# A change to a kernel

A Trainium2 kernel in raw Bass. Each change is traced through the code before it is run; then its result is given, and at the end why.

## The inputs

From the reference program:

~~~python
kernel_name = 'mk_perceiver_d2_seqx_r4_3bd6bf'
~~~

The reference program's inputs, by name, type and shape:

~~~text
x: float32 [1, 128, 256]
ctx_1024: float32 [1, 12544, 256]
mask_BxS2_bk0: bool [1, 12544]
L0_xattn_Wq: float32 [256, 1024]
L0_xattn_Wkv: float32 [256, 2048]
L0_xattn_Wo: float32 [1024, 256]
L0_xattn_bo: float32 [256]
L0_attn_alpha: float32 []
L0_attn_Wq: float32 [256, 256]
L0_attn_bq: float32 [256]
L0_attn_Wk: float32 [256, 256]
L0_attn_bk: float32 [256]
L0_attn_Wv: float32 [256, 256]
L0_attn_bv: float32 [256]
L0_attn_W_o: float32 [16, 16, 16]
L0_attn_Wfc: float32 [256, 256]
L0_attn_bfc: float32 [256]
L0_ffn_Wg: float32 [256, 8]
L0_ffn_bg: float32 [8]
L0_ffn_W1: float32 [8, 256, 512]
L0_ffn_b1: float32 [8, 512]
L0_ffn_W2: float32 [8, 512, 256]
L0_ffn_b2: float32 [8, 256]
L1_xattn_W: float32 [256, 256]
L1_xattn_b: float32 [256]
L1_attn_W_xproj: float32 [256, 96]
L1_attn_W_dt: float32 [64, 256]
L1_attn_b_dt: float32 [256]
L1_attn_A_log: float32 [256, 16]
L1_attn_D: float32 [256]
L1_ffn_gate_w: float32 [32, 256]
L1_ffn_gate_bias: float32 [32]
L1_ffn_expert_gate: float32 [32, 128, 256]
L1_ffn_expert_up: float32 [32, 128, 256]
L1_ffn_expert_down: float32 [32, 256, 128]
L1_ffn_shared_gate: float32 [256, 256]
L1_ffn_shared_up: float32 [256, 256]
L1_ffn_shared_down: float32 [256, 256]
~~~

## The kernel

This version passes the check below. Parts that the changes do not touch are left out, as marked.

~~~python
from contextlib import ExitStack
import concourse.bass as bass
from concourse import mybir
F32 = mybir.dt.float32
F32R = mybir.dt.float32r
BF16 = mybir.dt.bfloat16
I32 = mybir.dt.int32
U8 = mybir.dt.uint8
ALU = mybir.AluOpType
ACT = mybir.ActivationFunctionType
AX_X = mybir.AxisListType.X
P = 128
D = 256
KT = D // P
EPS = 1e-5
BIG = 1e30
NT = 7
CK = NT * P
HK = CK // 2
H0, DH0 = 16, 64
H1, DH1 = 16, 16
HPT = P // DH1
# ... lines 23 to 25 left out
EA = E1 + NS1
GR, TG, TE = 4, 2, 8
NST, DTR = 16, 64
def build(nc, t, out):
    with ExitStack() as top:
        def sb(name, shape, dt=F32, ctx=top):
            return ctx.enter_context(nc.sbuf_tensor(name, shape, dt))
        ps = top.enter_context(nc.psum_tensor("ps", [P, 8, 512], F32))
        named = {}
        def sem(name):
            if name not in named:
                named[name] = top.enter_context(nc.semaphore(name))
            return named[name]
        count = {}
        def link(eng, ins, name):
            count[name] = count.get(name, 0) + 1
            ins.then_inc(sem(name), 1)
            eng.wait_ge(sem(name), count[name])
        v = {}
        def keep(name, shape, dt=F32):
            v[name] = sb(name, shape, dt)
            return v[name]
# ... lines 48 to 70 left out
        def norm_vector(dve, n):
            if n > 0:
                dve.wait_ge(sem("res_ready"), n)
            link(dve, nc.vector.bn_stats(st6[:, :], res[:, :]), "norm_chain")
            link(dve, nc.vector.bn_aggr(mv[:, :], st6[:, :]), "norm_chain")
            nc.vector.tensor_scalar(vare[:, :], mv[:, 1:2], EPS, None, ALU.add).then_inc(sem("var_ready"), 1)
            dve.wait_ge(sem("rstd_ready"), n + 1)
            nc.vector.tensor_scalar(xn[:, :], res[:, :], mv[:, 0:1], rstd[:, 0:1], ALU.subtract,
                                    ALU.mult).then_inc(sem("xn_ready"), 1)
            dve.wait_ge(sem("xn_turned"), n + 1)
            nc.vector.tensor_copy(xnT[:, :, :], ps[:, 7, 0:D].rearrange("p (k q) -> p k q", k=KT)).then_inc(
                sem("xnT_ready"), 1)
        def norm_pool(pool, n):
            pool.wait_ge(sem("var_ready"), n + 1)
            nc.gpsimd.tensor_tensor(rstd[:, :], vare[:, :], minus_half[:, :], ALU.pow).then_inc(sem("rstd_ready"), 1)
        def norm_tensor(pe, n):
            pe.wait_ge(sem("xn_ready"), n + 1)
            for k in range(KT):
                mm = nc.tensor.transpose(ps[:, 7, k * P:(k + 1) * P], xn[:, k * P:(k + 1) * P], ident[:, :])
            mm.then_inc(sem("xn_turned"), 1)
            pe.wait_ge(sem("xnT_ready"), n + 1)
# ... lines 92 to 125 left out
def finish(nc, sem, res, out, stages):
    with nc.Block() as block:
        @block.sync
        def _(sp):
            sp.wait_ge(sem("res_ready"), stages)
            sp.dma_start(out[:, :], res[:, :]).then_inc(sem("out_stored"), 16)
            sp.wait_ge(sem("out_stored"), 16)
def q_ps(ps):
    return ps[:, 0:2, :].rearrange("p b (m q) -> p (b m) q", q=P)
def stage_context(nc, t, sb, sem, link, ps, norms, v):
# ... lines 136 to 139 left out
    AHEAD = 4
    RING = 2
    HG = 8
    SCALE = DH0 ** -0.5
    W = H0 * DH0
    WG = HG * DH0
    PAIRS = H0 // 2
    V_AT = (0, 1, 2, 3, 4, 5, 7)
    v_steps = [u for u in range(steps - HG) if u % HG in V_AT]
    with ExitStack() as keep:
        U = sb("U", [P, H0, P], F32, keep)
# ... lines 151 to 179 left out
        V = [V0, sb("V1", [P, NT, HG, P], F32R, keep)]
        S = [ps[:, 2 * i:2 * i + 2, 0:HK] for i in range(2)]
# ... lines 182 to 187 left out
        def piece_bank(p):
            return 4 + p % 4 if p < AHEAD else 7
        def first_bank(i):
            return (5, 6, 7, 6, 7, 6, 7)[i]
        def piece_of(p):
            return (p // 2) % RING, slice((p % 2) * HK, (p % 2 + 1) * HK)
        def v_high(g, i):
            return V[g % 2][:, i, :, 0:DH0]
        def v_low(g, i):
            return V[g % 2][:, i, :, DH0:P]
        def by_head(x):
            return x.rearrange("p (h c) -> p h c", c=DH0)
        with nc.Block() as block:
# ... lines 201 to 225 left out
                def split_context(c):
                    b = c % 2
                    pool.wait_ge(sem("rawT_in"), 16 * (c + 1))
                    if c >= 2:
                        pool.wait_ge(sem("piece_done"), H0 * (c - 1))
                    nc.gpsimd.tensor_copy(cTh[b][:, :, :], raw[:, :, :]).then_inc(sem("cT_split"), 1)
                    pool.wait_ge(sem("cT_split"), 2 * c + 1)
                    nc.gpsimd.tensor_tensor(cTl[b][:, :, :], raw[:, :, :], cTh[b][:, :, :].bitcast(F32),
                                            ALU.subtract).then_inc(sem("cT_split"), 1)
                def split_value_weight(part, n):
                    pool.wait_ge(sem("wv_in"), 16 * n)
                    link(pool, nc.gpsimd.tensor_copy(wvh[:, :, part], wv[:, :, part]), "pool_chain")
                    nc.gpsimd.tensor_tensor(wvl[:, :, part], wv[:, :, part], wvh[:, :, part].bitcast(F32),
                                            ALU.subtract).then_inc(sem("wv_split"), 1)
                def split_values(j):
                    g, i = j // NT + 1, j % NT
                    pool.wait_ge(sem("vraw_ready"), j + 1)
                    if g == 1:
                        pool.wait_ge(sem("q_done"), 1)
                        pool.wait_ge(sem("wk_split"), 4)
                    else:
                        pool.wait_ge(sem("pv_done"), HG * (g - 1))
                    link(pool, nc.gpsimd.tensor_copy(v_high(g, i), by_head(Vraw[:, j % 2, :])), "pool_chain")
                    nc.gpsimd.tensor_tensor(v_low(g, i), by_head(Vraw[:, j % 2, :]), v_high(g, i).bitcast(F32),
                                            ALU.subtract).then_inc(sem("v_split"), 1)
# ... lines 251 to 287 left out
                def high_parts(p):
                    act.wait_ge(sem("piece_done"), p + 1)
                    if p // 2 >= RING:
                        act.wait_ge(sem("scores_done"), p // 2 - RING + 1)
                    slot, cols = piece_of(p)
                    nc.scalar.copy(Kh[:, slot, cols], ps[:, piece_bank(p), 0:HK]).then_inc(sem("kh_ready"), 1)
                def exp_step(u):
                    par, h, b = (u // H0) % 2, u % H0, u % 8
                    act.wait_ge(sem("max_done"), u + 1)
                    if u >= 8:
                        act.wait_ge(sem("u_added"), u - 7)
                    nc.scalar.activation(al[:, b:b + 1], nm[:, 1 - par, h:h + 1], ACT.Exp,
                                         bias=nm[:, par, h:h + 1], scale=-1.0)
                    nc.scalar.activation(prob[:, :, :], S[u % 2], ACT.Exp, bias=nm[:, par, h:h + 1],
                                         scale=1.0, accum_out=rs[:, b:b + 1]).then_inc(sem("exp_done"), 1)
# ... lines 303 to 330 left out
            def _(dve):
# ... lines 332 to 336 left out
                def split_key_weight(part, n):
                    dve.wait_ge(sem("wk_in"), 16 * n)
                    nc.vector.tensor_copy(wkh[:, :, part], wk[:, :, part]).then_inc(sem("wk_split"), 1)
                    dve.wait_ge(sem("wk_split"), 2 * n - 1)
                    nc.vector.tensor_tensor(wkl[:, :, part], wk[:, :, part], wkh[:, :, part].bitcast(F32),
                                            ALU.subtract).then_inc(sem("wk_split"), 1)
                def low_parts(p):
                    dve.wait_ge(sem("kh_ready"), p + 1)
                    slot, cols = piece_of(p)
                    nc.vector.tensor_tensor(Kl[:, slot, cols], ps[:, piece_bank(p), 0:HK], Kh[:, slot, cols].bitcast(F32),
                                            ALU.subtract).then_inc(sem("kl_ready"), 1)
                def max_step(u):
                    par, h = (u // H0) % 2, u % H0
                    dve.wait_ge(sem("max_done"), u)
                    dve.wait_ge(sem("scores_done"), u // 2 + 1)
                    nc.vector.tensor_reduce(nmx[:, :], S[u % 2], mybir.AxisListType.XY, ALU.max,
                                            negate=True).then_inc(sem("chunk_max"), 1)
                    dve.wait_ge(sem("chunk_max"), u + 1)
                    nc.vector.tensor_scalar(nm[:, par, h:h + 1], nmx[:, :], nm[:, 1 - par, h:h + 1], None,
                                            ALU.min).then_inc(sem("max_done"), 1)
                def add_parts(u):
                    dve.wait_ge(sem("pv_done"), u + 1)
                    nc.vector.tensor_reduce(osb[:, :], OT_ps.rearrange("p (a q) -> p q a", a=2), AX_X,
                                            ALU.add).then_inc(sem("o_added"), 1)
                def update_sums(u):
                    h, b = u % H0, u % 8
                    dve.wait_ge(sem("p_turned"), u + 3)
                    nc.vector.scalar_tensor_tensor(U[:, h, :], U[:, h, :], al[:, b:b + 1], O_ps,
                                                   ALU.mult, ALU.add).then_inc(sem("u_added"), 1)
                def scale_sums(m):
                    h = 2 * m
                    dve.wait_ge(sem("u_added"), steps - H0 + h + 2)
                    nc.vector.reciprocal(rden[:, h:h + 2], den[:, h:h + 2])
                    link(dve, nc.vector.tensor_tensor(U[:, h:h + 2, 0:DH0], U[:, h:h + 2, 0:DH0], U[:, h:h + 2, DH0:P],
                                                      ALU.add), "post_chain")
                    nc.vector.tensor_tensor(U[:, h, :].rearrange("p (s c) -> p s c", s=2), U[:, h:h + 2, 0:DH0],
                                            rden[:, h:h + 2].unsqueeze(2).broadcast_to([P, 2, DH0]),
                                            ALU.mult).then_inc(sem("U_scaled"), 1)
# ... lines 375 to 438 left out
                def values(g, i, bank):
                    c, n = g // 2, 0
                    cols = (left, right)[g % 2]
                    for x, w in ((cTh[c % 2], wvh), (cTl[c % 2], wvh), (cTh[c % 2], wvl)):
                        for k in range(KT):
                            mm = nc.tensor.matmul(ps[:, bank, :], x[:, k, i * P:(i + 1) * P], w[:, k, cols],
                                                  start=(n == 0), stop=(n == 3 * KT - 1))
                            n += 1
                    mm.then_inc(sem("v_done"), 1)
                def scores(pair):
                    m, slot = pair % PAIRS, pair % RING
                    for half in range(2):
                        keys, n = slice(half * HK, (half + 1) * HK), 0
                        for w, x in ((qh, Kh), (qh, Kl), (ql, Kh)):
                            for s in range(2):
                                mm = nc.tensor.matmul(S[s][:, half, :], w[halves[s], m, :], x[halves[s], slot, keys],
                                                      start=(n == 0), stop=(n == 2))
                            n += 1
                    mm.then_inc(sem("scores_done"), 1)
                def turn_sums(u):
                    pe.wait_ge(sem("o_added"), u + 1)
                    return nc.tensor.transpose(O_ps, osb[:, :], ident[:, :])
# ... lines 461 to 475 left out
                def turn_heads(pairs, bank):
                    pe.wait_ge(sem("U_scaled"), pairs[-1] + 1)
                    for i, m in enumerate(pairs):
                        mm = nc.tensor.transpose(ps[:, bank, i * P:(i + 1) * P], U[:, 2 * m, :], ident[:, :])
                    mm.then_inc(sem("heads_turned"), 1)
                def project(pairs):
                    for m in pairs:
                        mm = nc.tensor.matmul(ps[:, 0, 0:D], oT[:, m, :], wo[:, m, :], start=False,
                                              stop=(m == PAIRS - 1))
                    return mm
# ... lines 486 to 564 left out
def stage_mix1(nc, t, sb, sem, link, ps, norms, v):
# ... lines 566 to 568 left out
    FACTOR = 2.5
    EB = 4
    blocks = [range(e, min(e + EB, EA)) for e in range(0, EA, EB)]
    with ExitStack() as own:
# ... lines 573 to 583 left out
        PAD = E1 // 2
# ... lines 585 to 591 left out
        def y_of(n, j):
            return ps[:, 4 + 2 * (n % 2) + j // 2, (j % 2) * D:(j % 2 + 1) * D]
        with nc.Block() as block:
            @block.vector
            def _(dve):
# ... lines 597 to 599 left out
                def gated(n):
                    b, w = n % 2, len(blocks[n]) * P
                    dve.wait_ge(sem("gate_ready"), n + 1)
                    if n >= 2:
                        dve.wait_ge(sem("y5_part"), EB // 2 * (n - 1))
                    nc.vector.tensor_tensor(act_[b][:, :, :].rearrange("p e q -> p (e q)")[:, 0:w], gate[b][:, 0:w],
                                            ps[:, 2 + b, 0:w], ALU.mult).then_inc(sem("act_ready"), 1)
# ... lines 607 to 610 left out
                for k in range(GR):
                    ins = nc.vector.max(best[:, k, :], ch[:, k * 8:(k + 1) * 8])
                link(dve, ins, "mix1_chain")
                link(dve, nc.vector.tensor_tensor(gs[:, :], best[:, :, 0], best[:, :, 1], ALU.add), "mix1_chain")
# ... lines 615 to 619 left out
                gated(0)
                link(dve, nc.vector.max(top[:, :], ch[:, :]), "mix1_chain")
                link(dve, nc.vector.tensor_scalar(run[0][:, PAD:], ch[:, :], top[:, TE - 1:TE], None, ALU.is_equal), "mix1_chain")
                link(dve, nc.vector.tensor_scalar(over[:, :], ch[:, :], top[:, TE - 1:TE], None, ALU.is_gt), "mix1_chain")
# ... lines 624 to 643 left out
                def add(n):
                    for j, e in enumerate(blocks[n]):
                        if j % 2 == 0:
                            dve.wait_ge(sem("y5_part"), e // 2 + 1)
                        y, w = y_of(n, j), comb[:, e:e + 1]
                        if e == 1:
                            ins = nc.vector.tensor_scalar(acc[1], y, w, None, ALU.mult)
                        else:
                            if e > 1:
                                dve.wait_ge(sem("y5_added"), e - 1)
                            ins = nc.vector.scalar_tensor_tensor(acc[e % 2], y, w, acc[e % 2], ALU.mult, ALU.add)
                        ins.then_inc(sem("y5_added"), 1)
# ... lines 656 to 662 left out
            def _(pool):
                norm_pool(pool, 5)
            @block.scalar
            def _(act):
                act.wait_ge(sem("logits1_done"), 1)
                nc.scalar.activation(sc[:, :], ps[:, 6, 0:E1], ACT.Exp, scale=-1.0).then_inc(sem("logits1_exp"), 1)
                def silu(n):
                    b, w = n % 2, len(blocks[n]) * F1
                    act.wait_ge(sem("gu_done"), n + 1)
                    if n >= 2:
                        act.wait_ge(sem("act_ready"), n - 1)
                    nc.scalar.activation(gate[b][:, 0:w], ps[:, b, 0:w], ACT.Silu).then_inc(sem("gate_ready"), 1)
                for n in range(len(blocks)):
                    silu(n)
# ... lines 677 to 684 left out
                def gate_up(n):
                    if n >= 2:
                        pe.wait_ge(sem("act_ready"), n - 1)
                    for bank, m in ((n % 2, wg), (2 + n % 2, wu)):
                        for j, e in enumerate(blocks[n]):
                            for k in range(KT):
                                mm = nc.tensor.matmul(ps[:, bank, j * P:(j + 1) * P], m[:, k, e * F1:(e + 1) * F1],
                                                      xnT[:, k, :], start=(k == 0), stop=(k == KT - 1))
                    mm.then_inc(sem("gu_done"), 1)
                def down(n):
                    pe.wait_ge(sem("act_ready"), n + 1)
                    if n >= 2:
                        pe.wait_ge(sem("y5_added"), EB * (n - 1))
                    for j, e in enumerate(blocks[n]):
                        mm = nc.tensor.matmul(y_of(n, j), act_[n % 2][:, j, :], wd[:, e, :], start=True, stop=True)
                        if j % 2 == 1:
                            mm.then_inc(sem("y5_part"), 1)
# ... lines 702 to 707 left out
def stage_scan(nc, t, sb, sem, link, ps, norms, v):
    norm_vector, norm_pool, norm_tensor = norms
    res, xn, xnT, ones, tri = v["res"], v["xn"], v["xnT"], v["ones"], v["tri"]
    LOG_EPS, CLAMP = -7.0, 20.0
    BD = 64
    NB = D // BD
    W = BD * NST
    with ExitStack() as own:
# ... lines 716 to 728 left out
        R = [sb(f"e_R{i}", [P, W], F32, own) for i in range(2)]
        inv = [sb(f"e_inv{i}", [P, W], F32, own) for i in range(2)]
        g = [sb(f"e_g{i}", [P, W], F32, own) for i in range(2)]
        def cn(x):
            return x.rearrange("p (c n) -> p c n", n=NST)
        def over_states(x):
            return x.unsqueeze(2).broadcast_to([P, BD, NST])
        def over_channels(x):
            return x.unsqueeze(1).broadcast_to([P, BD, NST])
        def bank2(n):
            return ps[:, n:n + 2, :].rearrange("p b n -> p (b n)")
        with nc.Block() as block:
            @block.sync
            def _(sp):
                sp.dma_start(ea[:, :], t["alog"].partition_broadcast(P)).then_inc(sem("alog_in"), 16)
                sp.dma_start(v["wg"][:, :, :], t["wg1"]).then_inc(sem("mix1_in"), 16)
                sp.dma_start(v["wu"][:, :, :], t["wu1"]).then_inc(sem("mix1_in"), 16)
                sp.dma_start(v["wd"][:, :, :], t["wd1"]).then_inc(sem("wd_in"), 16)
# ... lines 747 to 749 left out
                def inputs(n):
                    b, cols = n % 2, slice(n * BD, (n + 1) * BD)
                    if n >= 2:
                        pool.wait_ge(sem("sum_done"), n - 1)
                    nc.gpsimd.tensor_tensor(cn(g[b][:, :]), over_states(dx[:, cols]), over_channels(bc[:, 0:NST]),
                                            ALU.mult).then_inc(sem("g_ready"), 1)
# ... lines 756 to 771 left out
            def _(act):
                act.wait_ge(sem("absz_ready"), 1)
                nc.scalar.activation(u[:, :], u[:, :], ACT.Exp, scale=-1.0).then_inc(sem("u_ready"), 1)
                act.wait_ge(sem("alog_in"), 16)
                nc.scalar.activation(ea[:, :], ea[:, :], ACT.Exp).then_inc(sem("ea_done"), 1)
                for n in range(NB):
                    b = n % 2
                    act.wait_ge(sem("neg_ready"), n + 1)
                    nc.scalar.activation(inv[b][:, :], inv[b][:, :], ACT.Exp).then_inc(sem("inv_ready"), 1)
                    if n >= 2:
                        act.wait_ge(sem("y4_ready"), n - 1)
                    nc.scalar.activation(R[b][:, :], bank2(2 * b), ACT.Exp).then_inc(sem("R_ready"), 1)
            @block.vector
            def _(dve):
# ... lines 786 to 790 left out
                link(dve, nc.vector.tensor_copy(z[:, :], ps[:, 6, 0:D]), "scan_chain")
                nc.vector.scalar_tensor_tensor(u[:, :], z[:, :], -1.0, z[:, :], ALU.mult, ALU.max).then_inc(sem("absz_ready"), 1)
                nc.vector.tensor_scalar(pos[:, :], z[:, :], 0.0, None, ALU.max)
                dve.wait_ge(sem("u_ready"), 1)
                steps = 0
                def halved(op):
                    nonlocal steps
                    for cols in (slice(0, D // 2), slice(D // 2, D)):
                        if steps >= 2:
                            dve.wait_ge(sem("softplus_steps"), steps - 1)
                        op(cols).then_inc(sem("softplus_steps"), 1)
                        steps += 1
# ... lines 803 to 814 left out
                def decay(n):
                    if n < 2:
                        link(dve, nc.vector.tensor_tensor(cn(la[n][:, :]), over_states(delta[:, n * BD:(n + 1) * BD]),
                                                          cn(ea[:, n * W:(n + 1) * W]), ALU.mult), "scan_chain")
                    else:
                        dve.wait_ge(sem("la_product"), n - 1)
                    nc.vector.tensor_scalar(la[n][:, :], la[n][:, :], -1.0, LOG_EPS, ALU.mult, ALU.max).then_inc(sem("la_ready"), 1)
                def inputs(n):
                    b = n % 2
                    dve.wait_ge(sem("logR_done"), n + 1)
                    if n >= 2:
                        dve.wait_ge(sem("gi_ready"), n - 1)
                    nc.vector.tensor_scalar(inv[b][:, :], bank2(2 * b), -1.0, CLAMP, ALU.mult, ALU.min).then_inc(sem("neg_ready"), 1)
                def weighted(n):
                    b = n % 2
                    dve.wait_ge(sem("g_ready"), n + 1)
                    dve.wait_ge(sem("inv_ready"), n + 1)
                    nc.vector.tensor_tensor(g[b][:, :], g[b][:, :], inv[b][:, :], ALU.mult).then_inc(sem("gi_ready"), 1)
                def outputs(n):
                    b = n % 2
                    dve.wait_ge(sem("sum_done"), n + 1)
                    dve.wait_ge(sem("CR_ready"), n + 1)
                    link(dve, nc.vector.tensor_tensor(la[n][:, :], bank2(4 + 2 * b), R[b][:, :], ALU.mult), "scan_chain")
                    nc.vector.tensor_reduce(y[:, n * BD:(n + 1) * BD], cn(la[n][:, :]), AX_X, ALU.add).then_inc(sem("y4_ready"), 1)
                    dve.wait_ge(sem("y4_ready"), n + 1)
# ... lines 840 to 847 left out
                        decay(n + 2)
                    if n >= 2:
                        outputs(n - 2)
                    weighted(n)
                outputs(NB - 2)
                outputs(NB - 1)
                nc.vector.tensor_tensor(res[:, :], res[:, :], y[:, :], ALU.add).then_inc(sem("res_ready"), 1)
            @block.tensor
            def _(pe):
                norm_tensor(pe, 4)
                pe.wait_ge(sem("late_in"), 96)
                for k in range(KT):
                    mm = nc.tensor.matmul(ps[0:DTR, 4, 0:P], v["wxp"][:, k, 0:DTR], xnT[:, k, :], start=(k == 0), stop=(k == KT - 1))
                for k in range(KT):
                    mm = nc.tensor.matmul(ps[:, 5, 0:2 * NST], xnT[:, k, :], v["wxp"][:, k, DTR:DTR + 2 * NST],
                                          start=(k == 0), stop=(k == KT - 1))
                mm.then_inc(sem("dt_done"), 1)
                nc.tensor.matmul(ps[:, 6, 0:D], ones[0:1, :], v["bdt"][:, :], start=True, stop=False)
                pe.wait_ge(sem("dtT_ready"), 1)
                nc.tensor.matmul(ps[:, 6, 0:D], dtT[:, :], v["wdt"][:, :], start=False, stop=True).then_inc(sem("z_done"), 1)
                pe.wait_ge(sem("bc_ready"), 1)
                pe.wait_ge(sem("absz_ready"), 1)
                def log_R(n):
                    pe.wait_ge(sem("la_ready"), n + 1)
                    if n >= 2:
                        pe.wait_ge(sem("R_ready"), n - 1)
                        pe.wait_ge(sem("neg_ready"), n - 1)
                    for k in range(2):
                        mm = nc.tensor.matmul(ps[:, 2 * (n % 2) + k, :], tri[:, :], la[n][:, k * 512:(k + 1) * 512],
                                              start=True, stop=True)
                    mm.then_inc(sem("logR_done"), 1)
                def sums(n):
                    pe.wait_ge(sem("gi_ready"), n + 1)
                    if n >= 2:
                        pe.wait_ge(sem("y4_ready"), n - 1)
                    for k in range(2):
                        mm = nc.tensor.matmul(ps[:, 4 + 2 * (n % 2) + k, :], tri[:, :], g[n % 2][:, k * 512:(k + 1) * 512],
                                              start=True, stop=True)
                    mm.then_inc(sem("sum_done"), 1)
                log_R(0)
                log_R(1)
                for n in range(NB):
                    sums(n)
                    if n + 2 < NB:
                        log_R(n + 2)
def stage_relu_context(nc, t, sb, sem, link, ps, norms, v):
    norm_vector, norm_pool, norm_tensor = norms
    res, xnT, ident, wx, bx = v["res"], v["xnT"], v["ident"], v["wx"], v["bx"]
    chunks = t["ctxT"].shape[0]
    KG = 2 * KT
    NG = (NT + 1) // 2
    groups = KG * chunks
    early, split = v["early_groups"], v["early_splits"]
    ahead = v["groups_ahead"]
    done = [max(early, ahead)]
    for c in range(chunks):
        left = chunks - 1 - c
        share = -(-(groups - done[-1]) // left) if left > 0 else 0
        done.append(done[-1] + share)
    def first_use(C):
        return next((c for c in range(chunks) if done[c + 1] > KG * C), None)
    to_split = {c: [C for C in range(chunks) if KG * C >= done[0] and max(first_use(C) - 1, 0) == c]
                for c in range(chunks)}
    with ExitStack() as own:
        raw, cTh, cTl, kT = v["d_raw"], v["d_cTh"], v["d_cTl"], v["d_kT"]
        wxh, wxl = v["d_wxh"], v["d_wxl"]
        ring = len(kT)
        mrow = [sb(f"d_mrow{i}", [P, CK], U8, own) for i in range(2)]
        qT = sb("d_qT", [P, KT, P], F32, own)
        qh = sb("d_qh", [P, KT, P], F32R, own)
        ql = sb("d_ql", [P, KT, P], F32R, own)
        kTh = sb("d_kTh", [P, KT, CK], F32R, own)
        kTl = sb("d_kTl", [P, KT, CK], F32R, own)
        kNh = [sb(f"d_kNh{i}", [P, NT, D], F32R, own) for i in range(2)]
        kNl = [sb(f"d_kNl{i}", [P, NT, D], F32R, own) for i in range(2)]
        Sm = sb("d_Sm", [P, 2, HK], F32, own)
        prob = sb("d_prob", [P, 2, HK], F32, own)
        pTh = sb("d_pTh", [P, CK], F32R, own)
        pTl = sb("d_pTl", [P, CK], F32R, own)
        U = sb("d_U", [P, D], F32, own)
        den = sb("d_den", [P, 1], F32, own)
        rden = sb("d_rden", [P, 1], F32, own)
        nm = sb("d_nm", [P, 2], F32, own)
        nmx = sb("d_nmx", [P, 1], F32, own)
        al = sb("d_al", [P, 2], F32, own)
        rs = sb("d_rs", [P, 2], F32, own)
        S = ps[:, 2:4, 0:HK]
        O = ps[:, 6, 0:D]
        KB = [7, 4, 5, 7]
        PG = [range(0, 4), range(4, NT)]
        def part(x, g):
            return x[:, g // 2, (g % 2) * HK:(g % 2 + 1) * HK]
        def tiles_of(n):
            return slice(2 * n, min(2 * n + 2, NT))
        def rows_of(x, n):
            return x[:, tiles_of(n), :].rearrange("p a d -> p (a d)")
        def turned_cols(n):
            return slice(PG[n][0] * P, (PG[n][-1] + 1) * P)
        with nc.Block() as block:
            @block.sync
            def _(sp):
                def load_mask(c):
                    if c >= 2:
                        sp.wait_ge(sem("dmasked"), c - 1)
                    sp.dma_start(mrow[c % 2][:, :], t["mask"][c].partition_broadcast(P)).then_inc(
                        sem(f"dmask_in{c % 2}"), 16)
                load_mask(0)
                load_mask(1)
                masks = 2
                for C in range(v["early_loads"], chunks):
                    if C >= 2:
                        sp.wait_ge(sem("dcTl_ready"), C - 1)
                    sp.dma_start(raw[C % 2][:, :, :], t["ctxT"][C]).then_inc(sem(f"dctx_in{C % 2}"), 16)
                    if C >= 2 and masks < C - 1:
                        load_mask(masks)
                        masks += 1
                for c in range(masks, chunks):
                    load_mask(c)
            @block.gpsimd
            def _(pool):
                def split_low(C):
                    pool.wait_ge(sem("dcTh_ready"), C + 1)
                    nc.gpsimd.tensor_tensor(cTl[C % 2][:, :, :], raw[C % 2][:, :, :], cTh[C % 2][:, :, :].bitcast(F32),
                                            ALU.subtract).then_inc(sem("dcTl_ready"), 1)
                def keys_low(c, g):
                    pool.wait_ge(sem("dkTh_ready"), KG * c + g + 1)
                    nc.gpsimd.tensor_tensor(part(kTl, g), part(kT[c % ring], g), part(kTh, g).bitcast(F32),
                                            ALU.subtract).then_inc(sem("dkTl_ready"), 1)
                norm_pool(pool, 3)
                for C in range(split, (done[0] + KG - 1) // KG):
                    split_low(C)
                for g in range(KG):
                    keys_low(0, g)
                for c in range(chunks):
                    if c == 0:
                        for C in to_split[0]:
                            split_low(C)
                    if c + 1 < chunks:
                        for g in range(KG):
                            keys_low(c + 1, g)
                    for C in to_split[c]:
                        if c > 0:
                            split_low(C)
            @block.scalar
            def _(act):
                def keys(G):
                    C, g = G // KG, G % KG
                    act.wait_ge(sem("dk_done"), G + 1)
                    if C >= ring:
                        act.wait_ge(sem("dk_turned"), NG * (C - ring + 1))
                        act.wait_ge(sem("dkTl_ready"), KG * (C - ring + 1))
                    nc.scalar.activation(part(kT[C % ring], g), ps[:, G % 2, 0:HK], ACT.Relu, bias=bx[:, g // 2:g // 2 + 1],
                                         scale=1.0).then_inc(sem("dkT_ready"), 1)
                def split_high(C):
                    act.wait_ge(sem(f"dctx_in{C % 2}"), 16 * (C // 2 + 1))
                    if C >= 2:
                        act.wait_ge(sem("dk_done"), KG * (C - 1))
                    nc.scalar.copy(cTh[C % 2][:, :, :], raw[C % 2][:, :, :]).then_inc(sem("dcTh_ready"), 1)
                def rows_high(c, n):
                    act.wait_ge(sem("dk_turned"), NG * c + n + 1)
                    dst = rows_of(kNh[c % 2], n)
                    nc.scalar.copy(dst, ps[:, KB[n], 0:dst.shape[1]]).then_inc(sem("dkNh_ready"), 1)
                def exp_step(c):
                    b = c % 2
                    act.wait_ge(sem("dmax_done"), c + 1)
                    act.wait_ge(sem("du_free"), c + 1)
                    nc.scalar.activation(al[:, b:b + 1], nm[:, 1 - b:2 - b], ACT.Exp, bias=nm[:, b:b + 1], scale=-1.0)
                    nc.scalar.activation(prob[:, :, :], Sm[:, :, :], ACT.Exp, bias=nm[:, b:b + 1], scale=1.0,
                                         accum_out=rs[:, b:b + 1]).then_inc(sem("dexp_done"), 1)
                act.wait_ge(sem("wx_in"), 32)
                for C in range(split, (done[0] + KG - 1) // KG):
                    split_high(C)
                before = min(early + 2, done[0])
                for G in range(early, before):
                    keys(G)
                act.wait_ge(sem("dq_done"), 1)
                for m in range(KT):
                    nc.scalar.activation(qT[:, m, :], ps[:, 6, m * P:(m + 1) * P], ACT.Relu, bias=bx[:, m:m + 1],
                                         scale=1.0).then_inc(sem("dq_ready"), 1)
                for G in range(before, done[0]):
                    keys(G)
                for C in to_split[0]:
                    split_high(C)
                for n in range(NG):
                    rows_high(0, n)
                exp_step(0)
                for c in range(chunks):
                    for G in range(done[c], done[c + 1]):
                        keys(G)
                    if c > 0:
                        for C in to_split[c]:
                            split_high(C)
                    for n in range(2):
                        act.wait_ge(sem("dp_turned"), 2 * c + n + 1)
                        nc.scalar.copy(pTh[:, turned_cols(n)], ps[:, 4 + n, 0:len(PG[n]) * P]).then_inc(sem("dpTh_ready"), 1)
                    if c + 1 < chunks:
                        for n in range(NG):
                            rows_high(c + 1, n)
                        exp_step(c + 1)
            @block.vector
            def _(dve):
                norm_vector(dve, 3)
                nc.vector.memset(U[:, :], 0.0)
                nc.vector.memset(den[:, :], 0.0)
                nc.vector.memset(nm[:, :], BIG).then_inc(sem("du_free"), 1)
                dve.wait_ge(sem("dq_ready"), KT)
                link(dve, nc.vector.tensor_copy(qh[:, :, :], qT[:, :, :]), "relu_chain")
                nc.vector.tensor_tensor(ql[:, :, :], qT[:, :, :], qh[:, :, :].bitcast(F32),
                                        ALU.subtract).then_inc(sem("dq_split"), 1)
                def keys_high(c):
                    if c >= 1:
                        dve.wait_ge(sem("ds_done"), c)
                    for g in range(KG):
                        dve.wait_ge(sem("dkT_ready"), KG * c + g + 1)
                        nc.vector.tensor_copy(part(kTh, g), part(kT[c % ring], g)).then_inc(sem("dkTh_ready"), 1)
                def rows_low(c, n):
                    dve.wait_ge(sem("dkNh_ready"), NG * c + n + 1)
                    hi = rows_of(kNh[c % 2], n).bitcast(F32)
                    nc.vector.tensor_tensor(rows_of(kNl[c % 2], n), ps[:, KB[n], 0:hi.shape[1]], hi,
                                            ALU.subtract).then_inc(sem("dkNl_ready"), 1)
                def masked_max(c):
                    b = c % 2
                    dve.wait_ge(sem(f"dmask_in{b}"), 16 * (c // 2 + 1))
                    dve.wait_ge(sem("ds_done"), c + 1)
                    if c >= 1:
                        dve.wait_ge(sem("dexp_done"), c)
                    nc.vector.scalar_tensor_tensor(Sm[:, :, :], mrow[b][:, :].rearrange("p (a n) -> p a n", a=2), -BIG, S,
                                                   ALU.mult, ALU.add).then_inc(sem("dmasked"), 1)
                    dve.wait_ge(sem("dmasked"), c + 1)
                    nc.vector.tensor_reduce(nmx[:, :], Sm[:, :, :], mybir.AxisListType.XY, ALU.max,
                                            negate=True).then_inc(sem("dchunk_max"), 1)
                    dve.wait_ge(sem("dchunk_max"), c + 1)
                    nc.vector.tensor_scalar(nm[:, b:b + 1], nmx[:, :], nm[:, 1 - b:2 - b], None,
                                            ALU.min).then_inc(sem("dmax_done"), 1)
                keys_high(0)
                for n in range(NG):
                    rows_low(0, n)
                masked_max(0)
                for c in range(chunks):
                    b = c % 2
                    if c + 1 < chunks:
                        keys_high(c + 1)
                    for n in range(2):
                        dve.wait_ge(sem("dpTh_ready"), 2 * c + n + 1)
                        nc.vector.tensor_tensor(pTl[:, turned_cols(n)], ps[:, 4 + n, 0:len(PG[n]) * P],
                                                pTh[:, turned_cols(n)].bitcast(F32), ALU.subtract).then_inc(sem("dpTl_ready"), 1)
                    if c + 1 < chunks:
                        rows_low(c + 1, 0)
                        masked_max(c + 1)
                        for n in range(1, NG):
                            rows_low(c + 1, n)
                    dve.wait_ge(sem("dexp_done"), c + 1)
                    nc.vector.tensor_scalar(den[:, :], den[:, :], al[:, b:b + 1], rs[:, b:b + 1],
                                            ALU.mult, ALU.add)
                    dve.wait_ge(sem("dpv_done"), c + 1)
                    nc.vector.scalar_tensor_tensor(U[:, :], U[:, :], al[:, b:b + 1], O,
                                                   ALU.mult, ALU.add).then_inc(sem("du_free"), 1)
                dve.wait_ge(sem("du_free"), chunks + 1)
                link(dve, nc.vector.reciprocal(rden[:, :], den[:, :]), "relu_chain")
                nc.vector.scalar_tensor_tensor(res[:, :], U[:, :], rden[:, 0:1], res[:, :], ALU.mult,
                                               ALU.add).then_inc(sem("res_ready"), 1)
            @block.tensor
            def _(pe):
                def turn_keys(c, n):
                    pe.wait_ge(sem("dkT_ready"), KG * (c + 1))
                    for a, tile in enumerate(range(NT)[tiles_of(n)]):
                        for m in range(KT):
                            mm = nc.tensor.transpose(ps[:, KB[n], a * D + m * P:a * D + (m + 1) * P],
                                                     kT[c % ring][:, m, tile * P:(tile + 1) * P], ident[:, :])
                    mm.then_inc(sem("dk_turned"), 1)
                def scores(c):
                    halves = [slice(half * HK, (half + 1) * HK) for half in range(2)]
                    if c >= 1:
                        pe.wait_ge(sem("dmasked"), c)
                    for half, cols in enumerate(halves):
                        pe.wait_ge(sem("dkTh_ready"), KG * c + half + 3)
                        for q in (qh, ql):
                            for k in range(KT):
                                nc.tensor.matmul(S[:, half, :], q[:, k, :], kTh[:, k, cols],
                                                 start=(q is qh and k == 0), stop=False)
                    for half, cols in enumerate(halves):
                        pe.wait_ge(sem("dkTl_ready"), KG * c + half + 3)
                        for k in range(KT):
                            mm = nc.tensor.matmul(S[:, half, :], qh[:, k, :], kTl[:, k, cols], start=False,
                                                  stop=(k == KT - 1))
                    mm.then_inc(sem("ds_done"), 1)
                def weighted_sum(c):
                    b, n = c % 2, 0
                    pe.wait_ge(sem("du_free"), c + 1)
                    pe.wait_ge(sem("dkNl_ready"), NG * (c + 1))
                    pe.wait_ge(sem("dpTl_ready"), 2 * c + 2)
                    for p, x in ((pTh, kNh[b]), (pTh, kNl[b]), (pTl, kNh[b])):
                        for k in range(NT):
                            mm = nc.tensor.matmul(O, p[:, k * P:(k + 1) * P], x[:, k, :], start=(n == 0), stop=(n == 3 * NT - 1))
                            n += 1
                    mm.then_inc(sem("dpv_done"), 1)
                pe.wait_ge(sem("wx_split"), 1)
                before = min(early + 2, done[0])
                for G in range(early, before):
                    relu_keys(nc, pe, sem, v, G, ps[:, G % 2, 0:HK])
                norm_tensor(pe, 3)
                pe.wait_ge(sem("wx_in"), 32)
                for m in range(KT):
                    for k in range(KT):
                        mm = nc.tensor.matmul(ps[:, 6, m * P:(m + 1) * P], wx[:, k, m * P:(m + 1) * P],
                                              xnT[:, k, :], start=(k == 0), stop=(k == KT - 1))
                mm.then_inc(sem("dq_done"), 1)
                for G in range(before, done[0]):
                    relu_keys(nc, pe, sem, v, G, ps[:, G % 2, 0:HK])
                for n in range(NG):
                    if n == 3:
                        pe.wait_ge(sem("dkNl_ready"), 1)
                    turn_keys(0, n)
                pe.wait_ge(sem("dq_split"), 1)
                scores(0)
                for c in range(chunks):
                    for G in range(done[c], done[c + 1]):
                        relu_keys(nc, pe, sem, v, G, ps[:, G % 2, 0:HK])
                    pe.wait_ge(sem("dexp_done"), c + 1)
                    for n, tiles in enumerate(PG):
                        pe.wait_ge(sem("dkNl_ready"), NG * c + 2 + n)
                        for k in tiles:
                            mm = nc.tensor.transpose(ps[:, 4 + n, (k - tiles[0]) * P:(k - tiles[0] + 1) * P],
                                                     prob[:, :, :].rearrange("p a n -> p (a n)")[:, k * P:(k + 1) * P],
                                                     ident[:, :])
                        mm.then_inc(sem("dp_turned"), 1)
                    if c + 1 < chunks:
                        pe.wait_ge(sem("dkNl_ready"), NG * (c + 1))
                        turn_keys(c + 1, 0)
                        scores(c + 1)
                        for n in range(1, 3):
                            pe.wait_ge(sem("dpTl_ready"), 2 * c + n)
                            turn_keys(c + 1, n)
                        pe.wait_ge(sem("dkNl_ready"), NG * (c + 1) + 1)
                        turn_keys(c + 1, 3)
                    weighted_sum(c)
def relu_keys(nc, pe, sem, v, G, bank):
    KG = 2 * KT
    C, g, n = G // KG, G % KG, 0
    m, cols = g // 2, slice((g % 2) * HK, (g % 2 + 1) * HK)
    cTh, cTl = v["d_cTh"][C % 2], v["d_cTl"][C % 2]
    if G >= 2:
        pe.wait_ge(sem("dkT_ready"), G - 1)
    pe.wait_ge(sem("dcTl_ready"), C + 1)
    for w, c in ((v["d_wxh"], cTh), (v["d_wxl"], cTh), (v["d_wxh"], cTl)):
        for k in range(KT):
            mm = nc.tensor.matmul(bank, w[:, k, m * P:(m + 1) * P], c[:, k, cols], start=(n == 0), stop=(n == 3 * KT - 1))
            n += 1
    mm.then_inc(sem("dk_done"), 1)
def rank_select(nc, dve, link, name, val, n, k, wins, ties, rank, sel, below):
    by_i = val.unsqueeze(2).broadcast_to([P, n, n])
    by_j = val.unsqueeze(1).broadcast_to([P, n, n])
    nc.vector.tensor_tensor(wins, by_j, by_i, ALU.is_gt)
    link(dve, nc.vector.tensor_tensor(ties, by_j, by_i, ALU.is_equal), name)
    link(dve, nc.vector.tensor_tensor(ties, ties, below[:, 0:n, 0:n], ALU.mult), name)
    link(dve, nc.vector.tensor_tensor(wins, wins, ties, ALU.add), name)
    link(dve, nc.vector.tensor_reduce(rank, wins, AX_X, ALU.add), name)
    link(dve, nc.vector.tensor_scalar(sel, rank, float(k), None, ALU.is_lt), name)
def stage_mix0(nc, t, sb, sem, link, ps, norms, v):
    norm_vector, norm_pool, norm_tensor = norms
    res, xnT, ident = v["res"], v["xnT"], v["ident"]
    w1, w2, b1 = v["w1"], v["w2"], v["b1"]
    FT = F0 // P
    with ExitStack() as own:
        hT = [sb(f"c_hT{i}", [P, FT, P], F32, own) for i in range(2)]
        acc = [res[:, :], sb("c_acc", [P, D], F32, own)[:, :]]
        lg = sb("c_lg", [P, E0], F32, own)
        ex = sb("c_ex", [P, E0], F32, own)
        sel = sb("c_sel", [P, E0], F32, own)
        rank = sb("c_rank", [P, E0], F32, own)
        comb = sb("c_comb", [P, E0], F32, own)
        one = sb("c_one", [P, 4], F32, own)
        wins = sb("c_wins", [P, E0, E0], F32, own)
        ties = sb("c_ties", [P, E0, E0], F32, own)
        combT = sb("c_combT", [E0, P], F32, own)
        with nc.Block() as block:
            @block.gpsimd
            def _(pool):
                norm_pool(pool, 2)
                pool.wait_ge(sem("wx_in"), 32)
                nc.gpsimd.tensor_copy(v["d_wxh"][:, :, :], v["wx"][:, :, :]).then_inc(sem("wxh_ready"), 1)
                pool.wait_ge(sem("wxh_ready"), 1)
                nc.gpsimd.tensor_tensor(v["d_wxl"][:, :, :], v["wx"][:, :, :], v["d_wxh"][:, :, :].bitcast(F32),
                                        ALU.subtract).then_inc(sem("wx_split"), 1)
                pool.wait_ge(sem("dctx_in0"), 16)
                nc.gpsimd.tensor_copy(v["d_cTh"][0][:, :, :], v["d_raw"][0][:, :, :]).then_inc(sem("dcTh_ready"), 1)
                pool.wait_ge(sem("dcTh_ready"), 1)
                nc.gpsimd.tensor_tensor(v["d_cTl"][0][:, :, :], v["d_raw"][0][:, :, :], v["d_cTh"][0][:, :, :].bitcast(F32),
                                        ALU.subtract).then_inc(sem("dcTl_ready"), 1)
            @block.vector
            def _(dve):
                norm_vector(dve, 2)
                dve.wait_ge(sem("logits0_done"), 1)
                dve.wait_ge(sem("router0_in"), 48)
                link(dve, nc.vector.tensor_tensor(lg[:, :], ps[:, 6, 0:E0], v["bg"][:, :], ALU.add), "mix0_chain")
                nc.vector.tensor_reduce(one[:, 0:1], lg[:, :], AX_X, ALU.max, negate=True).then_inc(sem("lmax0_ready"), 1)
                dve.wait_ge(sem("lexp0_ready"), 1)
                link(dve, nc.vector.reciprocal(one[:, 2:3], one[:, 1:2]), "mix0_chain")
                link(dve, nc.vector.tensor_scalar(ex[:, :], ex[:, :], one[:, 2:3], None, ALU.mult), "mix0_chain")
                rank_select(nc, dve, link, "mix0_chain", ex[:, :], E0, 2, wins[:, :, :], ties[:, :, :], rank[:, :],
                            sel[:, :], v["below"])
                link(dve, nc.vector.tensor_tensor(ex[:, :], ex[:, :], sel[:, :], ALU.mult), "mix0_chain")
                link(dve, nc.vector.tensor_reduce(one[:, 3:4], ex[:, :], AX_X, ALU.add), "mix0_chain")
                link(dve, nc.vector.reciprocal(one[:, 3:4], one[:, 3:4]), "mix0_chain")
                nc.vector.tensor_scalar(comb[:, :], ex[:, :], one[:, 3:4], None, ALU.mult).then_inc(sem("comb0_ready"), 1)
                dve.wait_ge(sem("comb0_ready"), 1)
                def add(e):
                    dve.wait_ge(sem("y2_part"), e + 1)
                    y, w = ps[:, 4 + e % 2, 0:D], comb[:, e:e + 1]
                    if e == 1:
                        ins = nc.vector.tensor_scalar(acc[1], y, w, None, ALU.mult)
                    else:
                        if e > 1:
                            dve.wait_ge(sem("y2_added"), e - 1)
                        ins = nc.vector.scalar_tensor_tensor(acc[e % 2], y, w, acc[e % 2], ALU.mult, ALU.add)
                    ins.then_inc(sem("y2_added"), 1)
                add(0)
                add(1)
# ... lines 1266 to 1277 left out
                def rectified(e):
                    act.wait_ge(sem("h0_done"), e + 1)
                    if e >= 2:
                        act.wait_ge(sem("y2_part"), e - 1)
                    for f in range(FT):
                        ins = nc.scalar.activation(hT[e % 2][:, f, :], ps[:, e % 4, f * P:(f + 1) * P], ACT.Relu,
                                                   bias=b1[:, e * FT + f:e * FT + f + 1], scale=1.0)
                    ins.then_inc(sem("hT0_ready"), 1)
# ... lines 1286 to 1299 left out
                def hidden(e):
                    if e >= 4:
                        pe.wait_ge(sem("hT0_ready"), e - 3)
                    for f in range(FT):
                        for k in range(KT):
                            mm = nc.tensor.matmul(ps[:, e % 4, f * P:(f + 1) * P], w1[:, k, e, f * P:(f + 1) * P],
                                                  xnT[:, k, :], start=(k == 0), stop=(k == KT - 1))
                    mm.then_inc(sem("h0_done"), 1)
                def down(e):
                    pe.wait_ge(sem("hT0_ready"), e + 1)
                    if e >= 2:
                        pe.wait_ge(sem("y2_added"), e - 1)
                    for f in range(FT):
                        mm = nc.tensor.matmul(ps[:, 4 + e % 2, 0:D], hT[e % 2][:, f, :], w2[:, e * FT + f, :],
                                              start=(f == 0), stop=(f == FT - 1))
                    mm.then_inc(sem("y2_part"), 1)
# ... lines 1316 to 1328 left out
def stage_band(nc, t, sb, sem, link, ps, norms, v):
    norm_vector, norm_pool, norm_tensor = norms
    res, xnT, ident, ones, row0, hmask, dist = (v[n] for n in ("res", "xnT", "ident", "ones", "row0", "hmask", "dist"))
    SCALE = DH1 ** -0.5
    MAX_W, MIN_W = 120.0, 24.0
    with ExitStack() as own:
# ... lines 1335 to 1351 left out
        def part(x, m):
            return x[:, m * HPT:(m + 1) * HPT, :]
        def heads(x, m):
            return x[:, m * HPT:(m + 1) * HPT]
        def by_head(x):
            return x.rearrange("p (h d) -> p h d", h=H1)
        with nc.Block() as block:
# ... lines 1359 to 1376 left out
            def _(pool):
                norm_pool(pool, 1)
                pool.wait_ge(sem("s1_max"), 1)
                nc.gpsimd.tensor_tensor(part(s, 0), part(s, 0), heads(mx, 0).unsqueeze(2).broadcast_to([P, HPT, P]),
                                        ALU.subtract).then_inc(sem("s1_shifted0"), 1)
            @block.vector
            def _(dve):
# ... lines 1384 to 1388 left out
                nc.vector.scalar_tensor_tensor(flu[:, :], diff[:, :], -1.0, diff[:, :], ALU.mult,
                                               ALU.max).then_inc(sem("fluct_ready"), 1)
                nc.vector.tensor_tensor(dist[:, :], v["disti"][:, 0, :], v["disti"][:, 1, :], ALU.max)
                dve.wait_ge(sem("ea_ready"), 1)
                link(dve, nc.vector.tensor_scalar(sg[:, 1:2], sg[:, 0:1], 1.0, None, ALU.add), "band_chain")
# ... lines 1394 to 1414 left out
                for m in range(KT):
                    dve.wait_ge(sem("s1_done"), m + 1)
                    link(dve, nc.vector.scalar_tensor_tensor(
                        part(s, m), ps[:, 2 + 2 * m:4 + 2 * m, :].rearrange("p b (h q) -> p (b h) q", h=4),
                        SCALE, band[:, :].unsqueeze(1).broadcast_to([P, HPT, P]), ALU.mult, ALU.add), "band_chain")
                    nc.vector.tensor_reduce(heads(mx, m), part(s, m), AX_X, ALU.max).then_inc(sem("s1_max"), 1)
                dve.wait_ge(sem("s1_max"), KT)
                nc.vector.tensor_tensor(part(s, 1), part(s, 1), heads(mx, 1).unsqueeze(2).broadcast_to([P, HPT, P]),
# ... lines 1423 to 1447 left out
            def _(act):
                act.wait_ge(sem("band_in"), 112)
                nc.scalar.activation(sg[:, 0:1], v["alpha"][:, :], ACT.Exp, scale=-1.0).then_inc(sem("ea_ready"), 1)
                act.wait_ge(sem("signal_ready"), 1)
                nc.scalar.activation(sg[:, 7:8], sg[:, 6:7], ACT.Exp, scale=-1.0).then_inc(sem("es_ready"), 1)
                for m, shifted in enumerate(("s1_shifted0", "s1_shifted")):
                    act.wait_ge(sem(shifted), 1)
                    nc.scalar.activation(part(s, m), part(s, m), ACT.Exp).then_inc(sem(f"p1_ready{m}"), 1)
                act.wait_ge(sem("p1_turned"), 1)
                nc.scalar.copy(sT[:, 0:8, :], ps[:, 2:4, :].rearrange("p b (h q) -> p (b h) q", h=4)).then_inc(sem("p1T_a"), 1)
# ... lines 1458 to 1513 left out
    def rows(w):
        return w.reshape(w.shape[0] // P, P, -1).transpose(1, 0, 2)
    def cols(b):
        return b.reshape(-1, P).T
    def side_by_side(routed, shared):
        return rows(np.concatenate([a[routed].reshape(E1 * F1, D), a[shared]], 0).T)
# ... lines 1520 to 1547 left out
def kernel(**inputs):
# ... lines 1549 to 1555 left out
    for name, a in arrays.items():
        t[name] = nc.dram_tensor(f"in_{name}", a.shape, _mybir.dt.from_np(a.dtype), kind="ExternalInput").ap()
    out = nc.dram_tensor("out", (P, D), F32, kind="ExternalOutput").ap()
# ... lines 1559 to 1562 left out
~~~

## The check

Each version is built for the chip and then run in the instruction-level simulator with its race detector on. The run must end, and the outputs must be finite and agree with the reference within bounds. A version can fail by a data race, a semaphore race, a deadlock, NaN or inf, wrong values, a read of memory that it has not written, or a refusal by the build. The simulator fills memory that was never written with NaN and refuses most reads of bytes that still belong to an earlier tile.

## Change 1, to the kernel above

~~~diff
--- before.py
+++ after.py
@@ -1010,7 +1010,7 @@
                 def exp_step(c):
                     b = c % 2
                     act.wait_ge(sem("dmax_done"), c + 1)
-                    act.wait_ge(sem("du_free"), c + 1)
+                    act.wait_ge(sem("du_free"), max(c, 1))
                     nc.scalar.activation(al[:, b:b + 1], nm[:, 1 - b:2 - b], ACT.Exp, bias=nm[:, b:b + 1], scale=-1.0)
                     nc.scalar.activation(prob[:, :, :], Sm[:, :, :], ACT.Exp, bias=nm[:, b:b + 1], scale=1.0,
                                          accum_out=rs[:, b:b + 1]).then_inc(sem("dexp_done"), 1)
~~~

### Trace

1. There is one hunk, in `exp_step(c)` of `stage_relu_context` on the scalar queue. The wait on `du_free` goes from `c + 1` to `max(c, 1)`. The instructions behind it write `al[:, b]`, `prob` and `rs[:, b]`, read `nm` and `Sm`, and increment `dexp_done`. No buffer, bank or shape changes.

2. Values of the wait. `du_free` gets 1 from `nc.vector.memset(nm[:, :], BIG)` and 1 from each chunk's `U` update, all on the vector queue. Value c+1 therefore means the updates of chunks 0..c-1 are done, and value c means those of chunks 0..c-2. The new waits are c=0: 1, c=1: 1, c=2: 2, c=5: 5, last: chunks-1. So `exp_step(c)` may now run while U(c-1) is still pending.

3. Are `al` and `rs` overwritten too early? Both have two columns, with `b = c % 2`. Column b was last read by den(c-2) and U(c-2).
   - c=0 and c=1 are first writes.
   - For c=2, `du_free` at 2 is the memset plus U(0), the last reader of column 0. For c=5, value 5 includes U(3), which reads column 1. For the last chunk L, value L includes U(L-2).
   - The `den` update carries no increment but stands before U on the vector queue, which the Trainium skill's PSUM page calls strict FIFO, so U's increment comes after it.
   - U(c-1) may overlap `exp_step(c)`, but it reads column 1-b, which is different bytes.

   Depth two is exactly what the new wait protects.

4. `prob` has one copy. Does `exp_step(c+1)` overwrite it under the transposes of chunk c? The scalar loop of trip c runs `act.wait_ge(sem("dp_turned"), 2 * c + n + 1)` for n=0,1 before `exp_step(c + 1)`. For c=0 that is up to 2, both groups of transposes; for c=4 it is 10. Those waits close `prob` without `du_free`.

5. Inputs. `exp_step(c)` waits for `dmax_done` at c+1, so `Sm` and `nm[:, b]` of chunk c are written. `masked_max(c+1)` rewrites `Sm` and the other `nm` column only after `dexp_done` reaches c+1, that is after `exp_step(c)`. At c=0 column 1 of `nm` is BIG from the memset that `du_free` at 1 still covers.

6. The old wait also told the scalar queue, through U(c-1), that `dpv_done` for c-1 had come. Does any later scalar write need that?
   - `pTh` is single. The copy for chunk c must follow `weighted_sum(c-1)`. It waits for `dp_turned` at 2c+n+1. In the tensor queue the trip c-1 ends with `weighted_sum(c)` for its own c, and only then do the transposes of the next trip issue. The Trainium skill's TensorE page says matmuls start and end in program order (a transpose is a matmul there), so `dp_turned` of chunk c implies those reads are over. LDWEIGHTS pulled ahead only makes reads earlier, and the transposes read `prob`, already gated by `dexp_done`.
   - `kNh[(c+1) % 2]`, read by `weighted_sum(c-1)`, is written by `rows_high(c+1, n)` after `dk_turned` at NG*(c+1)+n+1. Even for n=0 that transpose stands after `weighted_sum(c-1)` on the tensor queue. Closed the same way.
   - `kT` and `cTh` keep their own waits: `dk_turned` and `dkTl_ready` for `kT`, `dk_done` for `cTh`.

7. Does an earlier `dexp_done` release other queues too soon? Transposes of chunk c into banks 4 and 5 wait for `dkNl_ready` at NG*c+2+n, which is rows 1 and 2, the former users of those banks. `pTl` of chunk c comes after the vector queue's own `dpv_done` wait of c-1. `kNl` writes for c+1 also follow that wait. `weighted_sum(c)` keeps `pe.wait_ge(sem("du_free"), c + 1)`, so bank 6 is not overwritten before U(c-1) has read `O`.

8. Can two increments meet one wait, or can a cycle form? `du_free` is raised only by the vector queue and `dexp_done` only by the scalar queue, each in order, with no clear. A lowered threshold on an existing count adds no cycle. At most `dexp_done` runs one ahead of the vector's wait, and that chunk's values sit in the other column.

9. Arithmetic is unchanged: U(c) uses `al[:, c%2]`, replaced only by `exp_step(c+2)`, which waits for c+2, the count after U(c). The partly omitted functions are not needed for this. The riskiest access is the write of `al[:, b]` and `rs[:, b]` beside a pending U(c-1); the two-column index and `max(c, 1)` close it. The forecast is a pass.

Verdict before the run: it passes the check (chance of passing: 94 in 100).

### Result

The version failed with a data race.

~~~text
RaceCondition: Single-core race (core 0)
READ(d_den) without proper synchronization with prior op WRITE(d_den) which is DVE instruction #1898, but this READ is only synchronized with DVE instructions through #1896.
Prior Instruction I-18401 : DVE TensorScalarPtr wait:S[dexp_done]>=13 out=[dt.float32@d_den_set:[[1, 128], [1, 1]]] in=[dt.float32@d_den_set:[[1, 128], [1, 1]], dt.float32@d_al_set:[[2, 128], [1, 1]], dt.float32@d_rs_set:[[2, 128], [1, 1]]] op0=AluOpType.mult reverse0=False op1=AluOpType.add reverse1=False apply_transpose=False is_tensor_scalar_addr=False is_scalar_tensor_tensor=False is_tensor_tensor_scan=False negate_second_output=False 
Current Instruction I-18409 : DVE TensorScalarPtr wait:S[dexp_done]>=14 out=[dt.float32@d_den_set:[[1, 128], [1, 1]]] in=[dt.float32@d_den_set:[[1, 128], [1, 1]], dt.float32@d_al_set+1:[[2, 128], [1, 1]], dt.float32@d_rs_set+1:[[2, 128], [1, 1]]] op0=AluOpType.mult reverse0=False op1=AluOpType.add reverse1=False apply_transpose=False is_tensor_scalar_addr=False is_scalar_tensor_tensor=False is_tensor_tensor_scan=False negate_second_output=False 
~~~

## Trying a fix

The message names two `den` updates on the vector queue: the write of c=12, waiting for `dexp_done` at 13, and the read of c=13, waiting for 14. The read is covered only through #1896; the write is #1898. Before the change, `exp_step(13)` waited for `du_free` at 14, raised by U(12), which stands behind den(12), so `dexp_done` at 14 carried that completion back. `max(c, 1)` waits only for 13, raised by U(11), and den(12) drops out. Queue order alone does not make a same-engine read after write safe. The repair must put completion of den(c-1) before den(c). U needs nothing: `weighted_sum(c)` still waits for `du_free` at c+1. A wait for that count directly before `den` supplies the lost edge and leaves the scalar queue's looser wait alone.

~~~diff
--- before.py
+++ after.py
@@ -1098,4 +1098,5 @@
                             rows_low(c + 1, n)
                     dve.wait_ge(sem("dexp_done"), c + 1)
+                    dve.wait_ge(sem("du_free"), c + 1)
                     nc.vector.tensor_scalar(den[:, :], den[:, :], al[:, b:b + 1], rs[:, b:b + 1],
                                             ALU.mult, ALU.add)
~~~

At c=13 the wait for 14 counts U(12), behind den(12); at c=0 the wait for 1 counts the `nm` memset, behind the `den` memset. Each counted increment stands earlier on the same queue, so no cycle arises. The two-column `al` and `rs` remain covered by `du_free` at c, and U(c-1) is ordered after U(c-2) through `weighted_sum(c-1)`, so the uncounted increment is ordered. A hidden second race is the small remaining risk. Chance of passing: 95 in 100.

The patched version passed the check.

The run confirms that completion of the earlier `den` update was the missing order; the patched version was not run on a chip. The patch cures the fault the check reported and keeps `max(c, 1)` whole. Its wait stands in every trip, while only the last trip lacked the order, so in the others it repeats what `dmasked` already gives. The final `du_free` wait at `chunks + 1` covers `reciprocal`, so no other printed place needs mending.

## Why change 1 failed

For the race detector, an in-place update on the vector queue needs its predecessor's completion, not only its place in the queue.

Middle trips survive the change. `masked_max(c + 1)` runs between the two updates and waits on its own `dmasked` and `dchunk_max`, which complete after den(c-1). The last trip skips it under `if c + 1 < chunks:`, so a fault first seen at c=13 points to 14 chunks.

What remains there is `dpTh_ready`, behind transposes that wait for `dkNl_ready` at 4*13+2+1 = 55, the third of the four `rows_low(13, n)`. The fourth and den(12) come after it.

On a chip: the VectorE page says the DRAIN does not make a same-engine read-after-write safe, but also that one intervening DVE op removed the measured stale reads. Here U(12) and two `pTl` instructions intervene, so probably only the checker objects (not run).

The trace in hindsight. No step visited the chain `nc.vector.tensor_scalar(den[:, :], den[:, :], ...)`. Step 3 mentions the `den` update only as a reader of column b of `al` and `rs`. Step 6 asked what the old wait "also told the scalar queue" and checked `pTh`, `kNh`, `kT` and `cTh`. It never asked what the vector queue learned back through `dexp_done`. Step 9's "Arithmetic is unchanged" took the accumulator's order for granted.

The printed code shows it. The `den` update has no `then_inc` and, in the failing version, no wait on an earlier vector instruction. A walk of the last trip, with the `if c + 1 < chunks:` blocks gone, leaves only `dpTh_ready` and `dexp_done` before `den`, and neither reaches den(12). Step 3's counts for `al` and `rs` hold, as do the `prob` check of step 4 and the bank checks of step 7; they missed the deciding place.

To carry over. When a wait on another engine is lowered, also trace which same-engine read-after-write it closed by the round trip, such as an in-place accumulator without its own semaphore. Walk the last loop trip, where guarded blocks and their waits drop out.
